# A change to a kernel

A Trainium2 kernel in raw Bass. Each change is traced through the code before it is run; then its result is given, and at the end why.

## The inputs

From the reference program:

~~~python
kernel_name = 'mk_cond_resid_d2_seqx_r8_5a005d'
~~~

The reference program's inputs, by name, type and shape:

~~~text
x: float32 [16, 128, 256]
cond_2048: float32 [16, 256]
L0_cond_W_ih: float32 [256, 768]
L0_cond_W_hh: float32 [256, 768]
L0_cond_b_ih: float32 [768]
L0_cond_b_hh: float32 [768]
L1_cond_ada_w: float32 [256, 1536]
L1_cond_ada_b: float32 [1536]
L1_cond_qkv_w: float32 [256, 6144]
L1_cond_qkv_b: float32 [6144]
L1_cond_out_w: float32 [2048, 256]
L1_cond_out_b: float32 [256]
L1_cond_ffn_w1: float32 [256, 1024]
L1_cond_ffn_b1: float32 [1024]
L1_cond_ffn_w2: float32 [1024, 256]
L1_cond_ffn_b2: float32 [256]
~~~

## The kernel

This version passes the check below. Parts that the changes do not touch are left out, as marked.

~~~python
import concourse.bass as bass
from concourse import mybir
from contextlib import ExitStack
import math
P = 128
B, T, D = 16, 128, 256
KD = D // P
GATES = 3 * D
GM = GATES // P
H, DH = 16, 128
INNER = H * DH
MLP = 4 * D
FM = MLP // P
ADA = 6 * D // P
QUAD = 4
NG = B // QUAD
N = QUAD * T
BS = 8
NBL = T // BS
GB = KD * B
assert BS * B == P
EPS = 1e-6
SCALE = DH ** -0.5
WCOLS = (3 * INNER * KD + H * D + KD * MLP + FM * D)
PB = 4
PC = WCOLS // (NBL * PB)
assert PC * PB * NBL == WCOLS
GK = 32 + 2 * GM
QKV_PIECES = -(-3 * INNER * KD // PC)
HEADS = NG * H
AHEAD = (0, 6, 8, 14)
NA = len(AHEAD)
ITEMS = [(e, n, 1, 0, B, 4, 2 * P) for n in range(NBL - 2) for e in range(NA)]
LAST_ITEMS = {"old": (0, NBL - 2, 1, 0, B, 2, 0), "new": (0, NBL - 1, 1, 0, QUAD, 3, 0), 1: (1, NBL - 2, 2, 0, B, 5, 0),
              "rest": (0, NBL - 1, 1, QUAD, B, 4, 0), 2: (2, NBL - 2, 2, 0, B, 4, 0), 3: (3, NBL - 2, 2, 0, B, 4, 0)}
LAST = {what: len(ITEMS) + i for i, what in enumerate(LAST_ITEMS)}
ITEMS += LAST_ITEMS.values()
WHOLE = [d for d in range(HEADS) if d % H not in AHEAD]
SLOTS = [(which, head) for head in AHEAD for which in range(2)]
SLOTS += [(which, head) for which in range(3) for head in range(H) if (which, head) not in SLOTS]
AHEAD_PIECES = -(-2 * NA * KD * DH // PC)
LAG = 3
TILES = NG * FM
HALF = N // 2
ROWS_AT, BACK_AT = 13, 17
FORWARD, BACK, HIGH = {4: 0, 6: 1}, {11: 0, 12: 1}, {12: 0, 14: 1}
ROW_TILES = {3: (0, 0), 4: (0, 1), 5: (1, 0), 6: (1, 1)}
STATS, CENTRE, MODULATE = {6: 0, 8: 1}, {10: 0, 11: 1}, {12: 0, 14: 1}
VAR = 9
LATER = {4: "rest", 6: 2, 9: 3}
REST_AT, SUM_AT, LOW_AT = 5, 11, 15
AHEAD_PLACE = {0: 0, 2: 1, 4: 2, 6: 3}
SUMS = {4: slice(0, 5), 7: slice(5, BS)}
MOD_FROM = 3
BI, BH, BA, BQ = 0, GM, 2 * GM, 2 * GM + ADA
BV = BQ + 2 * H
BO = BQ + 3 * H
B1 = BO + KD
B2 = B1 + FM
NB = B2 + KD
SH1, SC1, G1, SH2, SC2, G2 = (i * KD for i in range(6))
def build(nc, x, cols_in, cond_rows, gate_rows, W_ih, W_hh, ada_a, ada_r, ada_b, weights, out):
    f32, f16 = mybir.dt.float32, mybir.dt.float16
    ALU, ACT, AX = mybir.AluOpType, mybir.ActivationFunctionType, mybir.AxisListType
    ctx = ExitStack()
    with ctx:
        def sb(name, shape, dt=f32, scope=ctx):
            return scope.enter_context(nc.sbuf_tensor(name, shape, dt))
        def sem(name):
            return ctx.enter_context(nc.semaphore(name))
        ident = sb("ident", [P, P])
        w_hi = sb("w_hi", [P, WCOLS], f16)
        w_lo = sb("w_lo", [P, WCOLS], f16)
# ... lines 74 to 118 left out
        xr2 = sb("xr2", [P, KD, B, T])
        st6 = sb("st6", [P, QUAD, 6])
        part = sb("part", [P, 3, QUAD])
        mean = sb("mean", [P, QUAD])
        msq = sb("msq", [P, QUAD])
        mvar = sb("mvar", [P, QUAD])
        rstd = sb("rstd", [P, QUAD])
        veps = sb("veps", [P, QUAD])
        nat0 = sb("nat0", [P, QUAD, D])
        xn = sb("xn", [P, QUAD, D])
        v_hi = sb("v_hi", [P, 3, N], f16)
        v_lo = sb("v_lo", [P, 3, N], f16)
        pT_hi = sb("pT_hi", [P, QUAD, T], f16)
        pT_lo = sb("pT_lo", [P, QUAD, T], f16)
        aT_hi = sb("aT_hi", [P, 2, N], f16)
        aT_lo = sb("aT_lo", [P, 2, N], f16)
        prob = sb("prob", [P, QUAD, T])
        p_hi = sb("p_hi", [P, N], f16)
        p_lo = sb("p_lo", [P, N], f16)
        mx = sb("mx", [P, QUAD])
        nmx = sb("nmx", [P, QUAD])
        den = sb("den", [P, QUAD])
        rden = sb("rden", [P, QUAD])
        four = sb("four", [P, 4, N], f16)
        bank = [ctx.enter_context(nc.psum_tensor(f"bank{i}", [P, 512], f32)) for i in range(8)]
        wih32, whh32, adaw, adar = (xr[:, :, a:b, :].rearrange("p k n c -> p k (n c)")
                                    for a, b in ((0, 6), (6, 12), (12, 16), (8, 16)))
        yf = xn[:, :, :].rearrange("p j (k t) -> p j k t", k=KD)
        gated = xn[:, :, :].rearrange("p j d -> p (j d)").rearrange("p (k j t) -> p k j t", k=KD, j=QUAD)
        qT_hi, qT_lo, kT_hi, kT_lo = (four[:, i, :] for i in range(4))
        hid_hi, hid_lo = four[:, 0:2, :], four[:, 2:4, :]
# ... lines 150 to 153 left out
        AT_O = KD * 3 * INNER
# ... lines 155 to 159 left out
        w2_hi, w2_lo = (w[:, AT_2:WCOLS].rearrange("p (m c) -> p m c", m=FM) for w in (w_hi, w_lo))
        def sems(names):
            return [sem(n) for n in names.split()]
        stage_in = sems("stage_in0 stage_in1")
# ... lines 164 to 168 left out
         ada_mm, ada_add, ada_ok, piece_hi, piece_lo) = sems(
             "grow_in small_in adaw_in rest_in ident0 ident_ok const_ok zero_ok table_ok state_ok "
             "wih_h wih_l whh_h whh_l gpair0 ghi_ok gpair_ok sel_ok selrz_ok pick_ok rows_mm rows_ok "
             "ada_mm ada_add ada_ok piece_hi piece_lo")
        (r_mm, hn_mm, z_mm, r_ok, z_ok, n_ok, npre_ok, u_ok, hhi_ok, h32_ok, hlo_ok) = sems(
            "r_mm hn_mm z_mm r_ok z_ok n_ok npre_ok u_ok hhi_ok h32_ok hlo_ok")
        xt_hi, xt_lo, xp_lo, qk_mm, qk_h, qk_l = sems("xt_hi xt_lo xp_lo qk_mm qk_h qk_l")
        xr_ok, lb_T, lb_st, lb_ag, lb_ve, lb_r, lb_a, lb_b, lb_B, lb_hi, lb_lo = sems(
            "xr_ok lb_T lb_st lb_ag lb_ve lb_r lb_a lb_b lb_B lb_hi lb_lo")
        (ln_ag, ln_nat, ln_T, ln_st, ln_ve, ln_rstd, ln_xn, ln_B, ln_y, ln_hi, ln_lo) = sems(
            "ln_ag ln_nat ln_T ln_st ln_ve ln_rstd ln_xn ln_B ln_y ln_hi ln_lo")
        (q_mm, k_mm, v_mm, s_mm, a_mm, o_mm, q_h, k_h, v_h, q_l, k_l, v_l, s_mx, s_nm, s_exp, s_rd, s_pn,
         p_h, p_l, p_turn, a_h, a_l, o_gated, o_res) = sems(
             "q_mm k_mm v_mm s_mm a_mm o_mm q_h k_h v_h q_l k_l v_l s_mx s_nm s_exp s_rd s_pn "
             "p_h p_l p_turn a_h a_l o_gated o_res")
        (f_up, f_gelu, f_hi, f_lo, f_down, rest_a, rest_ok, f_out) = sems(
            "f_up f_gelu f_hi f_lo f_down rest_a rest_ok f_out")
        y_out = sem("y_out")
        block = ctx.enter_context(nc.Block())
        halves = (slice(0, GATES // 2), slice(GATES // 2, GATES))
        r_bank, z_bank, n_bank = (bank[0], bank[3]), (bank[1], bank[6]), (bank[2], bank[7])
        r_cols, z_cols = ([ps[:, 0:BS * GB].rearrange("p (t j) -> p t j", t=BS) for ps in pair]
                          for pair in (r_bank, z_bank))
        n_cols = [ps[:, :].rearrange("p (t j s) -> p t j s", t=BS, s=2) for ps in n_bank]
        row_ps, back_ps = bank[5][:, 0:D], bank[5][:, D:2 * D].rearrange("p (k c) -> p k c", k=KD)
        xr_v = xr[:, :, :, :].rearrange("p k n (b t) -> p k b n t", b=B)
        flat_prob = prob[:, :, :].rearrange("p j t -> p (j t)")
        def ahead_place(item, part):
            e, n, blocks, b0, b1, at, col = ITEMS[item]
            width = blocks * BS * (b1 - b0)
            ps = bank[at][:, col + part * width:col + (part + 1) * width].rearrange("p (b t) -> p b t", b=b1 - b0)
            return ps, slice(b0, b1), slice(n * BS, (n + blocks) * BS)
        def a_late(d):
            return d < HEADS - 1 and (d % H in AHEAD or (d + 1) % H in AHEAD)
        def whole_before(d):
            return sum(w < d for w in WHOLE)
        def tall_bank(d, which):
            return bank[which + (6 if d == WHOLE[1] else 0)]
        def down_bank(g, k):
            return bank[4 + k if g % 2 else 3 - 3 * k]
        def up_bank(t):
            return bank[(0, 1, 4, 2)[t] if t < 4 else 1 + t % 2]
        def by_block(ap):
            return ap.rearrange("p j (n t) -> p j n t", t=BS)
        @block.sync
        def _(sp):
            def load_x(n):
                sp.dma_start(x32[:, n % 4, :, :], x[n, :, :, :]).then_inc(x_in[n % 4], 16)
            def load_pieces(r):
                sp.dma_start(stage[:, r % 2, :], weights[:, r * PB * PC:(r + 1) * PB * PC]).then_inc(stage_in[r % 2], 16)
            sp.dma_start(grow[:, :], gate_rows).then_inc(grow_in, 16)
            load_x(0)
            sp.dma_start(small[:, :], cols_in).then_inc(small_in, 16)
            sp.wait_ge(whh_in[0], 16)
            load_x(1)
            sp.wait_ge(whh_in[1], 16)
            sp.dma_start(adaw[:, :, :], ada_a).then_inc(adaw_in, 16)
            sp.dma_start(condR[:, :, :], cond_rows).then_inc(adaw_in, 16)
            sp.dma_start(adab[:, :], ada_b[0:2 * D].unsqueeze(0).broadcast_to([P, 2 * D])).then_inc(adaw_in, 16)
            load_pieces(0)
            load_x(2)
            for r in range(NBL - 1):
                if r > 0:
                    sp.wait_ge(piece_lo, r * PB)
                load_pieces(r + 1)
                if r + 3 < NBL:
                    if r > 0:
                        sp.wait_ge(xr_ok, 2 * r)
                    load_x(r + 3)
                if r == 1:
                    sp.wait_ge(wih_l, 2 * KD)
                    sp.wait_ge(whh_l, 2 * KD)
                    sp.wait_ge(rows_mm, 2)
                    sp.dma_start(adar, ada_r).then_inc(rest_in, 16)
            def turn(d):
                for half_ok, src, dst in ((p_h, p_hi, pT_hi), (p_l, p_lo, pT_lo)):
                    sp.wait_ge(half_ok, d + 1)
                    if d > 0:
                        sp.wait_ge(a_mm, d)
                    sp.dma_start_transpose(dst[:, :, :], src[:, :]).then_inc(p_turn, 16)
            for d in range(HEADS):
                turn(d)
            for g in range(NG - 1):
                sp.wait_ge(f_out, g * QUAD + QUAD)
                quad = slice(g * QUAD, (g + 1) * QUAD)
                sp.dma_start(out[:, :, quad, :], xr2[:, :, quad, :]).then_inc(y_out, 16)
            for j in range(QUAD):
                sp.wait_ge(f_out, (NG - 1) * QUAD + j + 1)
                b = (NG - 1) * QUAD + j
                sp.dma_start(out[:, :, b, :], xr2[:, :, b, :]).then_inc(y_out, 16)
            sp.wait_ge(y_out, 16 * (NG - 1 + QUAD))
        @block.gpsimd
        def _(pool):
# ... lines 262 to 278 left out
            def piece_low(j, t1):
                pool.wait_ge(piece_hi, j + 1)
                pool.wait_ge(hlo_ok, t1 + 1)
                r, i = j // PB, j % PB
                gtt(w_lo[:, j * PC:(j + 1) * PC], stage[:, r % 2, i * PC:(i + 1) * PC], w_hi[:, j * PC:(j + 1) * PC], sub
                    ).then_inc(piece_lo, 1)
            def rows_rstd(n):
                pool.wait_ge(lb_ve, n + 1)
                gtt(rsb[:, :], veb[:, :], nhalf[:, 0:1], ALU.pow).then_inc(lb_r, 1)
            def x_low(n):
                pool.wait_ge(xt_hi, n + 1)
                gtt(xb_lo[:, n % 2, :, :], x32[:, n % 4, :, :], xb_hi[:, n % 2, :, :], sub).then_inc(xp_lo, 1)
            pool.wait_ge(const_ok, 1)
            for r in range(NBL):
# ... lines 293 to 296 left out
                if r < NBL - 2:
                    pool.wait_ge(hlo_ok, t0 + (4 if r > 0 else 5))
                    x_low(r + 2)
                late = 0 if r > 0 else 1
# ... lines 301 to 305 left out
            def norm_rstd(g):
                pool.wait_ge(ln_ve, g + 1)
                gtt(rstd[:, :], veps[:, :], nhalf[:, 0:QUAD], ALU.pow).then_inc(ln_rstd, 1)
            def behind_max(d):
                pool.wait_ge(s_nm, d)
            def norm_low(g, k):
                pool.wait_ge(ln_hi, 2 * g + 2)
                quad = slice(g * QUAD, (g + 1) * QUAD)
                gtt(y_lo[:, k, quad, :], yf[:, :, k, :], y_hi[:, k, quad, :], sub).then_inc(ln_lo, 1)
            def bias_rest(g, k):
                quad = slice(g * QUAD, (g + 1) * QUAD)
                pool.wait_ge(o_res, KD * (g + 1))
                gtt(xr_v[:, k, quad, :, :], xr_v[:, k, quad, :, :],
                    by_block(gb2[:, k, quad].unsqueeze(2).broadcast_to([P, QUAD, T])), add).then_inc(rest_a, 1)
            def sum_rest(g, k):
                quad = slice(g * QUAD, (g + 1) * QUAD)
                pool.wait_ge(rest_a, g * KD + k + 1)
                gtt(xr_v[:, k, quad, :, :], xr_v[:, k, quad, :, :], by_block(xr2[:, k, quad, :]), add
                    ).then_inc(rest_ok, 1)
# ... lines 325 to 344 left out
        def _(pe):
            def product(ps, w, a, start, stop):
                mm = nc.tensor.matmul
                mm(ps, w[0], a[0], start=start, stop=False, skip_group_check=True)
                mm(ps, w[1], a[0], start=False, stop=False, skip_group_check=True)
                return mm(ps, w[0], a[1], start=False, stop=stop, skip_group_check=True)
            def x_bias(n):
                for ps, at, width in ((r_bank, 0, GB), (z_bank, GB, GB), (n_bank, 2 * GB, 2 * GB)):
                    nc.tensor.matmul(ps[n % 2][:, 0:BS * width], gpair[:, :],
                                     pick[:, at:at + width].unsqueeze(1).broadcast_to([GK, BS, width]), start=True,
                                     stop=False, skip_group_check=True)
            def gate_cols(n, m):
                c = slice(m % 2 * B, (m % 2 + 1) * B)
                return (r_cols[n % 2][:, :, c], z_cols[n % 2][:, :, c], n_cols[n % 2][:, :, c, 1])[m // 2]
            def x_products(n, order):
                for m, k, i in order:
                    w, a = ((wih_hi, xb_hi), (wih_lo, xb_hi), (wih_hi, xb_lo))[i]
                    nc.tensor.matmul(gate_cols(n, m), w[:, k, m * P:(m + 1) * P], a[:, n % 2, k, :], start=False,
                                     stop=False, skip_group_check=True)
            def rows_T(n):
                pe.wait_ge(xr_ok, 2 * (n + 1))
                if 0 <= n - MOD_FROM < (ADA - G1) // 2:
                    pe.wait_ge(ada_add, 2 * (n - MOD_FROM + 1))
                for k in range(KD):
                    mm = nc.tensor.transpose(row_ps[:, k * P:(k + 1) * P], xr[:, k, n, :], ident[:, :])
                mm.then_inc(lb_T, 1)
            def rows_back(n):
                pe.wait_ge(lb_b, n + 1)
                for k in range(KD):
                    mm = nc.tensor.transpose(back_ps[:, k, :], rb[:, k * P:(k + 1) * P], ident[:, :])
                mm.then_inc(lb_B, 1)
            def row_modulation(half, k):
                mm = nc.tensor.matmul(bank[5 - half][:, 0:D], condR[:, k, :],
                                      adaw[:, k, half * D:(half + 1) * D], start=(k == 0), stop=(k == KD - 1))
                if k == KD - 1:
                    mm.then_inc(rows_mm, 1)
            def modulation(m):
                for k in range(KD):
                    mm = nc.tensor.matmul(bank[5][:, m % 2 * B:(m % 2 + 1) * B], adar[:, k, (m - G1) * P:(m - G1 + 1) * P], condT[:, k, :],
                                          start=(k == 0), stop=(k == KD - 1))
                mm.then_inc(ada_mm, 1)
# ... lines 386 to 390 left out
            for k in range(KD):
                for half in range(2):
                    pe.wait_ge(wih_l, 2 * k + half + 1)
                    x_products(0, [(m, k, i) for m in range(half * GM // 2, (half + 1) * GM // 2) for i in range(3)])
            before = slice(0, T - BS)
            early, middle, last = slice(0, T - 2 * BS), slice(T - 2 * BS, T - BS), slice(T - BS, T)
            def tall_parts(order, d, which, t):
                n = SLOTS.index((which, d))
                ps = tall_bank(d, which)[:, :].rearrange("p (j t) -> p j t", j=QUAD)[:, :, t]
                for k, i in order:
                    w, y = ((wq_hi, y_hi), (wq_lo, y_hi), (wq_hi, y_lo))[i]
                    mm = nc.tensor.matmul(ps, w[:, n, k, :], y[:, k, 0:QUAD, t], start=t.start == 0 and (k, i) == (0, 0),
                                          stop=(k, i) == (KD - 1, 2), skip_group_check=True)
                return mm
            def ahead(item, parts=(0, 1)):
                e = ITEMS[item][0]
                for part in parts:
                    ps, b, t = ahead_place(item, part)
                    if part == 0:
                        pe.wait_ge(lb_lo, t.stop // BS)
                        if 0 < item < LAST["old"]:
                            pe.wait_ge(qk_l, item)
                        elif item == LAST["rest"]:
                            pe.wait_ge(qk_l, LAST["old"])
                        elif item > LAST["rest"]:
                            pe.wait_ge(qk_l, item)
                    w = SLOTS.index((part, AHEAD[e]))
                    for k in range(KD):
                        mm = product(ps, (wq_hi[:, w, k, :], wq_lo[:, w, k, :]), (y_hi[:, k, b, t], y_lo[:, k, b, t]),
                                     k == 0, k == KD - 1)
                    if part == 1:
                        mm.then_inc(qk_mm, 1)
# ... lines 423 to 426 left out
                def high(m0):
                    for m in range(2):
                        for k in range(KD):
                            for half in (whh_hi, whh_lo):
                                nc.tensor.matmul(out(m0 + m), half[:, k, (m0 + m) * P:(m0 + m + 1) * P],
                                                 h_hi[:, k * B:(k + 1) * B, 1], start=False, stop=False,
                                                 skip_group_check=True)
                def low(m0):
                    for m in range(2):
                        for k in range(KD):
                            mm = nc.tensor.matmul(out(m0 + m), whh_hi[:, k, (m0 + m) * P:(m0 + m + 1) * P],
                                                  h_lo[:, k * B:(k + 1) * B], start=False, stop=k == KD - 1,
                                                  skip_group_check=True)
                    return mm
                def out(m):
                    c = slice(m % 2 * B, (m % 2 + 1) * B)
                    return (r_cols[r % 2][:, s, c], z_cols[r % 2][:, s, c], n_cols[r % 2][:, s, c, 0])[m // 2]
# ... lines 444 to 453 left out
                    low(2).then_inc(z_mm, 1)
                    return
                pe.wait_ge(hhi_ok, t1)
                high(0)
                high(4)
                pe.wait_ge(hlo_ok, t1)
                low(0).then_inc(r_mm, 1)
                low(4).then_inc(hn_mm, 1)
                high(2)
                low(2).then_inc(z_mm, 1)
            products = [(m, k, i) for m in range(GM) for k in range(KD) for i in range(3)]
            share = (0, 0, 7, 9, 22, 25, 31, 32, 36)
            share_0 = (0, 0, 12, 20, 23, 26, 29, 32, 36)
            share_1 = (0, 5, 10, 14, 19, 23, 28, 32, 36)
            for r in range(NBL):
                for s in range(BS):
                    gru_step(r, s)
                    if s == 0 and r > 0:
                        if r == 1:
                            pe.wait_ge(rows_ok, 2)
                        elif r == 2:
                            pe.wait_ge(piece_lo, AHEAD_PIECES)
                        if r > 1:
                            ahead(NA * (r - 2))
                        rows_T(r - 1)
                    elif s == 5 and r > 0:
                        rows_back(r - 1)
                    if 0 <= r - MOD_FROM < (ADA - G1) // 2 and s == 7:
                        pe.wait_ge(rest_in, 16)
                        pe.wait_ge(lb_lo, r)
                        for i in range(2):
                            modulation(G1 + 2 * (r - MOD_FROM) + i)
                    if r < NBL - 1:
                        if s == (1 if r > 1 else 0):
                            x_bias(r + 1)
                            if r > 0:
                                pe.wait_ge(xp_lo, r)
                        elif s == 1 and r == 0:
                            pe.wait_ge(xt_lo, 2)
                        now = share_0 if r == 0 else share_1 if r == 1 else share
                        x_products(r + 1, products[now[s]:now[s + 1]])
                    if r > 1 and s > 0 and s in AHEAD_PLACE:
                        ahead(NA * (r - 2) + AHEAD_PLACE[s])
                    elif s == 7 and r == NBL - 1:
                        ahead(LAST["old"])
                    if r == 0 and s in ROW_TILES:
                        if s == 3:
                            pe.wait_ge(adaw_in, 48)
                        row_modulation(*ROW_TILES[s])
                    elif r == NBL - 1:
                        if s == 1:
                            pe.wait_ge(piece_lo, QKV_PIECES)
# ... lines 506 to 516 left out
            def norm_rows(g):
                pe.wait_ge(o_res, KD * (g + 1))
                pe.wait_ge(ln_y, 2 * g)
                for j in range(QUAD):
                    for k in range(KD):
                        at = (j % 2 * KD + k) * P
                        mm = nc.tensor.transpose(bank[6 + j // 2][:, at:at + P], xr2[:, k, g * QUAD + j, :], ident[:, :])
                    if j % 2:
                        mm.then_inc(ln_T, 1)
            def norm_back(g):
                pe.wait_ge(ln_xn, 2 * g + 2)
                for j in range(QUAD):
                    for k in range(KD):
                        at = (j % 2 * KD + k) * P
                        mm = nc.tensor.transpose(bank[6 + j // 2][:, at:at + P], xn[:, j, k * P:(k + 1) * P], ident[:, :])
                    if j % 2:
                        mm.then_inc(ln_B, 1)
            def pair_rows(g, pair):
                pe.wait_ge(o_res, KD * (g + 1))
                if pair:
                    pe.wait_ge(ln_nat, 2 * g + 1)
                elif g > 0:
                    pe.wait_ge(ln_y, 2 * g)
                for i in range(2 * KD):
                    mm = nc.tensor.transpose(bank[4][:, i * P:(i + 1) * P], xr2[:, i % KD, g * QUAD + 2 * pair + i // KD, :],
                                             ident[:, :])
                mm.then_inc(ln_T, 1)
            def pair_back(g, pair):
                pe.wait_ge(ln_xn, 2 * g + pair + 1)
                if pair:
                    pe.wait_ge(ln_y, 2 * g + 1)
                else:
                    pe.wait_ge(ln_nat, 2 * g + 2)
                for i in range(2 * KD):
                    k = i % KD
                    mm = nc.tensor.transpose(bank[4][:, i * P:(i + 1) * P], xn[:, 2 * pair + i // KD, k * P:(k + 1) * P],
                                             ident[:, :])
                mm.then_inc(ln_B, 1)
            def project_out(d):
                g, head = d // H, d % H
                pe.wait_ge(a_l, d + 1)
                for k in range(KD):
                    if g > 0 and head == 0:
                        pe.wait_ge(o_gated, KD * (g - 1) + k + 1)
                    w = slice(head * D + k * P, head * D + (k + 1) * P)
                    mm = product(bank[6 + k][:, :], (wo_hi[:, w], wo_lo[:, w]), (aT_hi[:, d % 2, :], aT_lo[:, d % 2, :]),
                                 head == 0, head == H - 1)
                if head == H - 1:
                    mm.then_inc(o_mm, 1)
            def tall(d, which, free, ready):
                g, head = d // H, d % H
                pe.wait_ge(free, 1 if d == WHOLE[2] else whole_before(d))
                w = SLOTS.index((which, head))
                for k in range(KD):
                    mm = product(bank[which][:, :], (wq_hi[:, w, k, :], wq_lo[:, w, k, :]),
                                 (y_hi[:, k, g * QUAD:(g + 1) * QUAD, :], y_lo[:, k, g * QUAD:(g + 1) * QUAD, :]),
                                 k == 0, k == KD - 1)
                mm.then_inc(ready, 1)
            def queries(d):
                tall(d, 0, q_l, q_mm)
            def keys(d):
                tall(d, 1, k_l, k_mm)
# ... lines 579 to 600 left out
                if d > 0:
                    pe.wait_ge(s_exp, d)
                for j in range(QUAD):
                    c = slice(j * T, (j + 1) * T)
                    if head in AHEAD:
                        e, b = AHEAD.index(head), g * QUAD + j
                        q, k = (tuple(half[:, e, part, b, :] for half in (qk_hi, qk_lo)) for part in range(2))
                    else:
                        q, k = (qT_hi[:, c], qT_lo[:, c]), (kT_hi[:, c], kT_lo[:, c])
                    mm = product(bank[3][:, c], q, k, j == 0, True)
                mm.then_inc(s_mm, 1)
            def attend(d):
                pe.wait_ge(p_turn, 32 * (d + 1))
                if d == 0:
                    pe.wait_ge(qk_l, LAST[1] + 1)
                if d > 0:
                    pe.wait_ge(a_l, d)
                for j in range(QUAD):
                    c = slice(j * T, (j + 1) * T)
                    mm = product(bank[5][:, c], (v_hi[:, d % 3, c], v_lo[:, d % 3, c]),
                                 (pT_hi[:, j, :], pT_lo[:, j, :]), j == 0, True)
                mm.then_inc(a_mm, 1)
            def up(t):
                g, m = t // FM, t % FM
                quad = slice(g * QUAD, (g + 1) * QUAD)
                if m == 0:
                    pe.wait_ge(ln_lo, KD * (g + 1))
                if t == 2:
                    pe.wait_ge(ln_y, 2 * (NG - 1))
                elif t == 3:
                    pe.wait_ge(v_l, HEADS)
                elif t > 3:
                    pe.wait_ge(f_gelu, t - 1)
                w = slice(m * P, (m + 1) * P)
                for k in range(KD):
                    mm = product(up_bank(t)[:, :], (w1_hi[:, k, w], w1_lo[:, k, w]),
                                 (y_hi[:, k, quad, :], y_lo[:, k, quad, :]), k == 0, k == KD - 1)
                mm.then_inc(f_up, 1)
            def down(t):
# ... lines 640 to 651 left out
                mm.then_inc(f_down, 1)
            def down_half(m, k, half):
                w, c = slice(k * P, (k + 1) * P), slice(half * HALF, (half + 1) * HALF)
                return product(bank[4 + 2 * half + k][:, 0:HALF], (w2_hi[:, m, w], w2_lo[:, m, w]),
                               (hid_hi[:, m % 2, c], hid_lo[:, m % 2, c]), m == 0, m == FM - 1)
            def last_down():
                for half in range(2):
                    pe.wait_ge(f_lo, TILES + half)
                    for k in range(KD):
                        mm = down_half(FM - 1, k, half)
                    mm.then_inc(f_down, 1)
# ... lines 663 to 734 left out
        def _(act):
# ... lines 736 to 739 left out
            def x_high(n):
                act.wait_ge(x_in[n % 4], (n // 4 + 1) * 16)
                nc.scalar.activation(xb_hi[:, n % 2, :, :], x32[:, n % 4, :, :], copy).then_inc(xt_hi, 1)
            def y_high(n):
                act.wait_ge(lb_B, n + 1)
                nc.scalar.activation(y_hi[:, :, :, n * BS:(n + 1) * BS],
                                     back_ps.rearrange("p k (b t) -> p k b t", b=B), copy).then_inc(lb_hi, 1)
            def modulation_out(m):
                act.wait_ge(ada_mm, (m - G1) // 2 * 2 + 2)
                nc.scalar.activation(ada[:, m, :], bank[5][:, m % 2 * B:(m % 2 + 1) * B], ident_f, bias=bT[:, BA + m:BA + m + 1]).then_inc(ada_add, 1)
            def piece_high(j):
                r, i = j // PB, j % PB
                if i == 0:
                    act.wait_ge(stage_in[r % 2], (r // 2 + 1) * 16)
                nc.scalar.activation(w_hi[:, j * PC:(j + 1) * PC], stage[:, r % 2, i * PC:(i + 1) * PC], copy
                                     ).then_inc(piece_hi, 1)
            def ahead_high(item):
                e = ITEMS[item][0]
                act.wait_ge(qk_mm, item + 1)
                for part in range(2):
                    ps, b, t = ahead_place(item, part)
                    at = BQ + part * H + AHEAD[e]
                    op = nc.scalar.activation(qk_hi[:, e, part, b, t], ps, ident_f, bias=bT[:, at:at + 1])
                op.then_inc(qk_h, 1)
            act.wait_ge(zero_ok, 1)
            nc.scalar.activation(zg[:, :], zr[:, :, 0], ACT.Sigmoid).then_inc(table_ok, 1)
            def gate_high(hi, full, landed, done, k, c):
                act.wait_ge(landed[k], 16)
                nc.scalar.activation(hi[:, k, c], full[:, k, c], copy).then_inc(done, 1)
            x_high(0)
            for k in range(KD):
# ... lines 771 to 775 left out
            for r in range(NBL):
                for s in range(BS):
                    t1 = r * BS + (s + 1)
                    act.wait_ge(r_mm, t1)
                    nc.scalar.activation(zr[:, :, 1], r_cols[r % 2][:, s, :], ACT.Sigmoid).then_inc(r_ok, 1)
                    act.wait_ge(z_mm, t1)
                    nc.scalar.activation(zg[:, :], z_cols[r % 2][:, s, :], ACT.Sigmoid).then_inc(z_ok, 1)
                    nc.scalar.activation(zz[:, :, 1], z_cols[r % 2][:, s, :], ACT.Sigmoid, scale=-1.0)
                    act.wait_ge(npre_ok, t1)
                    nc.scalar.activation(nu[:, :, 0], npre[:, :, 1], ACT.Tanh).then_inc(n_ok, 1)
                    if r == 0 and s == 0:
# ... lines 787 to 802 left out
            ahead_high(LAST["new"])
            def norm_high(g, half):
                act.wait_ge(ln_y, 2 * g + half + 1)
                two = slice(2 * half, 2 * half + 2)
                b = slice(g * QUAD + 2 * half, g * QUAD + 2 * half + 2)
                nc.scalar.activation(y_hi[:, :, b, :].rearrange("p k j t -> p j k t"), yf[:, two, :, :], copy
                                     ).then_inc(ln_hi, 1)
            def gate_out(g, k, seqs=range(QUAD)):
                act.wait_ge(o_mm, g + 1)
                if g > 0:
                    act.wait_ge(ln_lo, KD * g)
                for j in seqs:
                    b = g * QUAD + j
                    op = nc.scalar.activation(gated[:, k, j, :], bank[6 + k][:, j * T:(j + 1) * T], ident_f,
                                              bias=gbo[:, k, b:b + 1], scale=ada[:, G1 + k, b:b + 1])
                if seqs[-1] == QUAD - 1:
                    op.then_inc(o_gated, 1)
            def norm_copy(g, pair):
                act.wait_ge(ln_T, 2 * g + pair + 1)
                nc.scalar.activation(nat0[:, 2 * pair:2 * pair + 2, :], bank[4][:, :].rearrange("p (j d) -> p j d", j=2),
                                     copy).then_inc(ln_nat, 1)
            def prob_high(d):
                act.wait_ge(s_pn, d + 1)
                if d > 0:
                    act.wait_ge(p_turn, 32 * d)
                nc.scalar.activation(p_hi[:, :], flat_prob, copy).then_inc(p_h, 1)
            def softmax(d):
                act.wait_ge(s_nm, d + 1)
                if d > 0:
                    act.wait_ge(p_l, d)
                for j in range(QUAD):
                    op = nc.scalar.activation(prob[:, j, :], bank[3][:, j * T:(j + 1) * T], ACT.Exp,
                                              bias=nmx[:, j:j + 1], scale=SCALE, accum_out=den[:, j:j + 1])
                op.then_inc(s_exp, 1)
            def query_high(d):
                act.wait_ge(q_mm, whole_before(d) + 1)
                if d > 1:
                    act.wait_ge(s_mm, d)
                nc.scalar.activation(qT_hi[:, :], tall_bank(d, 0)[:, :], ident_f,
                                     bias=bT[:, BQ + d % H:BQ + d % H + 1]).then_inc(q_h, 1)
            def key_high(d):
                act.wait_ge(k_mm, whole_before(d) + 1)
                nc.scalar.activation(kT_hi[:, :], tall_bank(d, 1)[:, :], ident_f,
                                     bias=bT[:, BQ + H + d % H:BQ + H + d % H + 1]).then_inc(k_h, 1)
            def value_high(d):
                act.wait_ge(v_mm, d + 1)
                nc.scalar.activation(v_hi[:, d % 3, :], bank[2][:, :], copy).then_inc(v_h, 1)
            def attend_high(d):
                act.wait_ge(a_mm, d + 1)
                nc.scalar.activation(aT_hi[:, d % 2, :], bank[5][:, :], ident_f,
                                     bias=bT[:, BV + d % H:BV + d % H + 1]).then_inc(a_h, 1)
            def feed_forward(t, parts=(slice(0, N),)):
                a = t % 2
                act.wait_ge(f_up, t + 1)
                if t > 1:
                    act.wait_ge(f_lo, t - 1)
                    act.wait_ge(f_down, t - 1)
                for i, c in enumerate(parts):
                    nc.scalar.activation(hf[:, a, c], up_bank(t)[:, c], ACT.Gelu,
                                         bias=bT[:, B1 + t % FM:B1 + t % FM + 1]).then_inc(f_gelu, 1)
                    act.wait_ge(f_gelu, t + i + 1)
                    nc.scalar.activation(hid_hi[:, a, c], hf[:, a, c], copy).then_inc(f_hi, 1)
            query_high(1)
            key_high(1)
# ... lines 867 to 921 left out
        def _(dve):
# ... lines 923 to 927 left out
            def spread(src, n):
                return src.unsqueeze(2).broadcast_to([P, n, B])
# ... lines 930 to 935 left out
            def gate_low(lo, full, hi, high, done, k, c, no):
                dve.wait_ge(high, no)
                tt(lo[:, k, c], full[:, k, c], hi[:, k, c], ALU.subtract).then_inc(done, 1)
            def x_low(n):
                dve.wait_ge(xt_hi, n + 1)
                tt(xb_lo[:, n % 2, :, :], x32[:, n % 4, :, :], xb_hi[:, n % 2, :, :], ALU.subtract).then_inc(xt_lo, 1)
# ... lines 942 to 954 left out
            def rows_sum(n, t):
                dve.wait_ge(h32_ok, n * BS + t.stop)
                tt(xr[:, :, n, :].rearrange("p k (b t) -> p k b t", b=B)[:, :, :, t],
                   x32[:, n % 4, :, :].rearrange("p k (t b) -> p k b t", b=B)[:, :, :, t],
                   hs[:, n % 2, t, :, 1].rearrange("p t (k b) -> p k b t", b=B), ALU.add).then_inc(xr_ok, 1)
            def rows_stats(n):
                dve.wait_ge(lb_T, n + 1)
                nc.vector.bn_stats(stb[:, :], row_ps).then_inc(lb_st, 1)
            def rows_var(n):
                dve.wait_ge(lb_st, n + 1)
                nc.vector.bn_aggr(mvb[:, :], stb[:, :]).then_inc(lb_ag, 1)
                dve.wait_ge(lb_ag, n + 1)
                nc.vector.tensor_scalar_add(veb[:, :], mvb[:, 1:2], EPS).then_inc(lb_ve, 1)
            def rows_scale(n):
                dve.wait_ge(lb_ag, n + 1)
                dve.wait_ge(rows_ok, 2)
                stt(ra[:, :], row_ps, mvb[:, 0:1], scale_rows[:, :], ALU.subtract, ALU.mult).then_inc(lb_a, 1)
            def rows_shift(n):
                dve.wait_ge(lb_a, n + 1)
                dve.wait_ge(lb_r, n + 1)
                stt(rb[:, :], ra[:, :], rsb[:, :], shift_rows[:, :], ALU.mult, ALU.add).then_inc(lb_b, 1)
            def y_low(n):
                dve.wait_ge(lb_hi, n + 1)
                at = slice(n * BS, (n + 1) * BS)
                tt(y_lo[:, :, :, at], back_ps.rearrange("p k (b t) -> p k b t", b=B), y_hi[:, :, :, at],
                   ALU.subtract).then_inc(lb_lo, 1)
            def row_modulation(half):
                dve.wait_ge(rows_mm, half + 1)
                if half == 0:
                    tt(shift_rows[:, :], bank[5][:, 0:D], adab[:, 0:D], ALU.add).then_inc(rows_ok, 1)
                else:
                    stt(scale_rows[:, :], bank[4][:, 0:D], 1.0, adab[:, D:2 * D], ALU.add, ALU.add
                        ).then_inc(rows_ok, 1)
            def modulation_gates():
                dve.wait_ge(ada_add, ADA - G1)
                nc.vector.tensor_scalar_add(ada[:, SC2:SC2 + KD, :], ada[:, SC2:SC2 + KD, :], 1.0).then_inc(ada_ok, 1)
                for dst, gate_tile, bias in ((gbo, G1, BO), (gb2, G2, B2)):
                    tt(dst[:, :, :], ada[:, gate_tile:gate_tile + KD, :], spread(bT[:, bias:bias + KD], KD), ALU.mult
                       ).then_inc(ada_ok, 1)
            def ahead_low(item, parts=(0, 1)):
                e = ITEMS[item][0]
                dve.wait_ge(qk_h, item + 1)
                for part in parts:
                    ps, b, t = ahead_place(item, part)
                    at = BQ + part * H + AHEAD[e]
                    op = stt(qk_lo[:, e, part, b, t], ps, bT[:, at:at + 1], qk_hi[:, e, part, b, t], ALU.add, ALU.subtract)
                    if part == 1:
                        op.then_inc(qk_l, 1)
            row_work = {0: rows_stats, 1: rows_var, 2: rows_scale, 3: rows_shift, 5: y_low}
            for r in range(NBL):
                for s in range(BS):
# ... lines 1006 to 1013 left out
                    before = hs[:, 1 - r % 2, BS - 1, :, 1] if s == 0 else hs[:, r % 2, s - 1, :, 1]
                    tt(nu[:, :, 1], zg[:, :], before, ALU.mult).then_inc(u_ok, 1)
                    dve.wait_ge(u_ok, t1)
                    dve.wait_ge(n_ok, t1)
# ... lines 1018 to 1023 left out
                    dve.wait_ge(h32_ok, t1)
                    tt(h_lo[:, :], hs[:, r % 2, s, :, 1], h_hi[:, :, 1], ALU.subtract).then_inc(hlo_ok, 1)
                    if r > 0 and s in row_work:
                        row_work[s](r - 1)
# ... lines 1028 to 1042 left out
            def rows(g, j):
                return nat0[:, j, :] if g < NG - 1 else bank[6 + j // 2][:, j % 2 * D:(j % 2 + 1) * D]
            def norm_stats(g, pair):
                if g < NG - 1:
                    dve.wait_ge(ln_nat, 2 * g + pair + 1)
                else:
                    dve.wait_ge(ln_T, 2 * g + pair + 1)
                for j in (2 * pair, 2 * pair + 1):
                    nc.vector.bn_stats(st6[:, j, :], rows(g, j)).then_inc(ln_st, 1)
            def norm_var(g):
                dve.wait_ge(ln_st, g * QUAD + QUAD)
                even_mean, even_m2, odd_mean, odd_m2 = (st6[:, :, i] for i in (1, 2, 4, 5))
                tt(part[:, 0, :], even_mean, odd_mean, ALU.add).then_inc(ln_ag, 1)
                tt(part[:, 1, :], even_mean, odd_mean, ALU.subtract).then_inc(ln_ag, 1)
                tt(part[:, 2, :], even_m2, odd_m2, ALU.add).then_inc(ln_ag, 1)
                dve.wait_ge(ln_ag, g * 6 + 3)
                ts(mean[:, :], part[:, 0, :], 0.5, None, ALU.mult).then_inc(ln_ag, 1)
                stt(msq[:, :], part[:, 1, :], 0.25, part[:, 1, :], ALU.mult, ALU.mult).then_inc(ln_ag, 1)
                ts(mvar[:, :], part[:, 2, :], 1.0 / D, EPS, ALU.mult, ALU.add).then_inc(ln_ag, 1)
                dve.wait_ge(ln_ag, g * 6 + 6)
                tt(veps[:, :], msq[:, :], mvar[:, :], ALU.add).then_inc(ln_ve, 1)
            def norm_scale(g, pair):
                dve.wait_ge(ln_rstd, g + 1)
                for j in (2 * pair, 2 * pair + 1):
                    op = ts(xn[:, j, :], rows(g, j), mean[:, j:j + 1], rstd[:, j:j + 1],
                            ALU.subtract, ALU.mult)
                op.then_inc(ln_xn, 1)
            def norm_modulate(g, pair):
                dve.wait_ge(ln_B, 2 * g + pair + 1)
                if g > 0:
                    dve.wait_ge(ln_lo, KD * g)
                turned = bank[4] if g < NG - 1 else bank[6 + pair]
                for i in range(2 * KD):
                    j, k = 2 * pair + i // KD, i % KD
                    b = g * QUAD + j
                    op = ts(yf[:, j, k, :], turned[:, i * P:(i + 1) * P], ada[:, SC2 + k, b:b + 1],
                            ada[:, SH2 + k, b:b + 1], ALU.mult, ALU.add)
                op.then_inc(ln_y, 1)
            def score_max(d):
                dve.wait_ge(s_mm, d + 1)
                nc.vector.reduce_max(mx[:, :], bank[3][:, :].rearrange("p (j s) -> p j s", j=QUAD),
                                     AX.X).then_inc(s_mx, 1)
                dve.wait_ge(s_mx, d + 1)
                nc.vector.tensor_scalar_mul(nmx[:, :], mx[:, :], -SCALE).then_inc(s_nm, 1)
            def value_low(d):
                dve.wait_ge(v_h, d + 1)
                tt(v_lo[:, d % 3, :], bank[2][:, :], v_hi[:, d % 3, :], ALU.subtract).then_inc(v_l, 1)
            def prob_low(d):
                dve.wait_ge(p_h, d + 1)
                tt(p_lo[:, :], flat_prob, p_hi[:, :], ALU.subtract).then_inc(p_l, 1)
            def softmax(d):
                dve.wait_ge(s_exp, d + 1)
                nc.vector.reciprocal(rden[:, :], den[:, :]).then_inc(s_rd, 1)
                dve.wait_ge(s_rd, d + 1)
                tt(prob[:, :, :], prob[:, :, :], rden[:, :].unsqueeze(2).broadcast_to([P, QUAD, T]),
                   ALU.mult).then_inc(s_pn, 1)
            def query_low(d):
                dve.wait_ge(q_h, whole_before(d) + 1)
                stt(qT_lo[:, :], tall_bank(d, 0)[:, :], bT[:, BQ + d % H:BQ + d % H + 1], qT_hi[:, :], ALU.add,
                    ALU.subtract).then_inc(q_l, 1)
            def key_low(d):
                dve.wait_ge(k_h, whole_before(d) + 1)
                stt(kT_lo[:, :], tall_bank(d, 1)[:, :], bT[:, BQ + H + d % H:BQ + H + d % H + 1], kT_hi[:, :], ALU.add,
                    ALU.subtract).then_inc(k_l, 1)
            def attend_low(d):
                dve.wait_ge(a_h, d + 1)
                stt(aT_lo[:, d % 2, :], bank[5][:, :], bT[:, BV + d % H:BV + d % H + 1], aT_hi[:, d % 2, :], ALU.add,
                    ALU.subtract).then_inc(a_l, 1)
            def residual(g, k):
                quad = slice(g * QUAD, (g + 1) * QUAD)
                dve.wait_ge(o_gated, KD * g + k + 1)
                tt(by_block(xr2[:, k, quad, :]), by_block(gated[:, k, :, :]), xr_v[:, k, quad, :, :], ALU.add
                   ).then_inc(o_res, 1)
            def feed_forward(t, parts=(slice(0, N),)):
                for i, c in enumerate(parts):
                    dve.wait_ge(f_hi, t + i + 1)
                    tt(hid_lo[:, t % 2, c], hf[:, t % 2, c], hid_hi[:, t % 2, c], ALU.subtract).then_inc(f_lo, 1)
            def sum_group(g, seqs):
                dve.wait_ge(f_down, (g + 1) * FM + (seqs[0] // 2 if g == NG - 1 else 0))
                dve.wait_ge(rest_ok, KD * (g + 1))
                for j in seqs:
# ... lines 1124 to 1215 left out
def kernel(**inputs):
# ... lines 1217 to 1224 left out
    def by_partition(w):
        return w.reshape(-1, P, w.shape[-1]).transpose(1, 0, 2)
# ... lines 1227 to 1249 left out
    for name, value in host.items():
        v = _np.ascontiguousarray(value)
        arrays[f"in_{name}"] = v
        args.append(nc.dram_tensor(f"in_{name}", v.shape, mybir.dt.from_np(v.dtype), kind="ExternalInput").ap())
    args.append(nc.dram_tensor("out", (P, KD, B, T), mybir.dt.float32, kind="ExternalOutput").ap())
# ... lines 1255 to 1259 left out
~~~

## The check

Each version is built for the chip and then run in the instruction-level simulator with its race detector on. The run must end, and the outputs must be finite and agree with the reference within bounds. A version can fail by a data race, a semaphore race, a deadlock, NaN or inf, wrong values, a read of memory that it has not written, or a refusal by the build. The simulator fills memory that was never written with NaN and refuses most reads of bytes that still belong to an earlier tile.

## Change 1, to the kernel above

~~~diff
--- before.py
+++ after.py
@@ -47,6 +47,7 @@
 ROW_TILES = {3: (0, 0), 4: (0, 1), 5: (1, 0), 6: (1, 1)}
 STATS, CENTRE, MODULATE = {6: 0, 8: 1}, {10: 0, 11: 1}, {12: 0, 14: 1}
 VAR = 9
+TWO_FROM = 10
 LATER = {4: "rest", 6: 2, 9: 3}
 REST_AT, SUM_AT, LOW_AT = 5, 11, 15
 AHEAD_PLACE = {0: 0, 2: 1, 4: 2, 6: 3}
@@ -128,13 +129,11 @@
         xn = sb("xn", [P, QUAD, D])
         v_hi = sb("v_hi", [P, 3, N], f16)
         v_lo = sb("v_lo", [P, 3, N], f16)
-        pT_hi = sb("pT_hi", [P, QUAD, T], f16)
-        pT_lo = sb("pT_lo", [P, QUAD, T], f16)
+        pT0 = sb("pT0", [P, 2, N], f16)
         aT_hi = sb("aT_hi", [P, 2, N], f16)
         aT_lo = sb("aT_lo", [P, 2, N], f16)
         prob = sb("prob", [P, QUAD, T])
-        p_hi = sb("p_hi", [P, N], f16)
-        p_lo = sb("p_lo", [P, N], f16)
+        p0 = sb("p0", [P, 2, N], f16)
         mx = sb("mx", [P, QUAD])
         nmx = sb("nmx", [P, QUAD])
         den = sb("den", [P, QUAD])
@@ -178,9 +177,9 @@
         (ln_ag, ln_nat, ln_T, ln_st, ln_ve, ln_rstd, ln_xn, ln_B, ln_y, ln_hi, ln_lo) = sems(
             "ln_ag ln_nat ln_T ln_st ln_ve ln_rstd ln_xn ln_B ln_y ln_hi ln_lo")
         (q_mm, k_mm, v_mm, s_mm, a_mm, o_mm, q_h, k_h, v_h, q_l, k_l, v_l, s_mx, s_nm, s_exp, s_rd, s_pn,
-         p_h, p_l, p_turn, a_h, a_l, o_gated, o_res) = sems(
+         p_h, p_l, p_even, p_odd, a_h, a_l, o_gated, o_res) = sems(
              "q_mm k_mm v_mm s_mm a_mm o_mm q_h k_h v_h q_l k_l v_l s_mx s_nm s_exp s_rd s_pn "
-             "p_h p_l p_turn a_h a_l o_gated o_res")
+             "p_h p_l p_even p_odd a_h a_l o_gated o_res")
         (f_up, f_gelu, f_hi, f_lo, f_down, rest_a, rest_ok, f_out) = sems(
             "f_up f_gelu f_hi f_lo f_down rest_a rest_ok f_out")
         y_out = sem("y_out")
@@ -200,6 +199,16 @@
             return ps, slice(b0, b1), slice(n * BS, (n + blocks) * BS)
         def a_late(d):
             return d < HEADS - 1 and (d % H in AHEAD or (d + 1) % H in AHEAD)
+        p_bufs, pT_bufs = ([(first[:, 0, :], first[:, 1, :]), (w_hi[:, at:at + N], w_lo[:, at:at + N])]
+                           for first, at in ((p0, 0), (pT0, N)))
+        def p_parts(d):
+            return p_bufs[d % 2 if d > TWO_FROM else 0]
+        def pT_parts(d):
+            return [half.rearrange("p (j t) -> p j t", j=QUAD) for half in pT_bufs[d % 2 if d > TWO_FROM else 0]]
+        def turned(d):
+            return (p_even, p_odd)[d % 2], 32 * (d // 2 + 1)
+        def p_before(d):
+            return d if d <= TWO_FROM else d - 1
         def whole_before(d):
             return sum(w < d for w in WHOLE)
         def tall_bank(d, which):
@@ -241,11 +250,11 @@
                     sp.wait_ge(rows_mm, 2)
                     sp.dma_start(adar, ada_r).then_inc(rest_in, 16)
             def turn(d):
-                for half_ok, src, dst in ((p_h, p_hi, pT_hi), (p_l, p_lo, pT_lo)):
+                for half_ok, src, dst in zip((p_h, p_l), p_parts(d), pT_parts(d)):
                     sp.wait_ge(half_ok, d + 1)
                     if d > 0:
-                        sp.wait_ge(a_mm, d)
-                    sp.dma_start_transpose(dst[:, :, :], src[:, :]).then_inc(p_turn, 16)
+                        sp.wait_ge(a_mm, p_before(d))
+                    sp.dma_start_transpose(dst, src).then_inc((p_even, p_odd)[d % 2], 16)
             for d in range(HEADS):
                 turn(d)
             for g in range(NG - 1):
@@ -463,6 +472,7 @@
                 low(2).then_inc(z_mm, 1)
             products = [(m, k, i) for m in range(GM) for k in range(KD) for i in range(3)]
             share = (0, 0, 7, 9, 22, 25, 31, 32, 36)
+            share_m = (0, 0, 7, 10, 24, 27, 33, 36, 36)
             share_0 = (0, 0, 12, 20, 23, 26, 29, 32, 36)
             share_1 = (0, 5, 10, 14, 19, 23, 28, 32, 36)
             for r in range(NBL):
@@ -490,7 +500,7 @@
                                 pe.wait_ge(xp_lo, r)
                         elif s == 1 and r == 0:
                             pe.wait_ge(xt_lo, 2)
-                        now = share_0 if r == 0 else share_1 if r == 1 else share
+                        now = share_0 if r == 0 else share_1 if r == 1 else share_m if 0 <= r - MOD_FROM < (ADA - G1) // 2 else share
                         x_products(r + 1, products[now[s]:now[s + 1]])
                     if r > 1 and s > 0 and s in AHEAD_PLACE:
                         ahead(NA * (r - 2) + AHEAD_PLACE[s])
@@ -610,7 +620,7 @@
                     mm = product(bank[3][:, c], q, k, j == 0, True)
                 mm.then_inc(s_mm, 1)
             def attend(d):
-                pe.wait_ge(p_turn, 32 * (d + 1))
+                pe.wait_ge(*turned(d))
                 if d == 0:
                     pe.wait_ge(qk_l, LAST[1] + 1)
                 if d > 0:
@@ -618,7 +628,7 @@
                 for j in range(QUAD):
                     c = slice(j * T, (j + 1) * T)
                     mm = product(bank[5][:, c], (v_hi[:, d % 3, c], v_lo[:, d % 3, c]),
-                                 (pT_hi[:, j, :], pT_lo[:, j, :]), j == 0, True)
+                                 [half[:, j, :] for half in pT_parts(d)], j == 0, True)
                 mm.then_inc(a_mm, 1)
             def up(t):
                 g, m = t // FM, t % FM
@@ -824,8 +834,8 @@
             def prob_high(d):
                 act.wait_ge(s_pn, d + 1)
                 if d > 0:
-                    act.wait_ge(p_turn, 32 * d)
-                nc.scalar.activation(p_hi[:, :], flat_prob, copy).then_inc(p_h, 1)
+                    act.wait_ge(*turned(p_before(d) - 1))
+                nc.scalar.activation(p_parts(d)[0], flat_prob, copy).then_inc(p_h, 1)
             def softmax(d):
                 act.wait_ge(s_nm, d + 1)
                 if d > 0:
@@ -1089,7 +1099,7 @@
                 tt(v_lo[:, d % 3, :], bank[2][:, :], v_hi[:, d % 3, :], ALU.subtract).then_inc(v_l, 1)
             def prob_low(d):
                 dve.wait_ge(p_h, d + 1)
-                tt(p_lo[:, :], flat_prob, p_hi[:, :], ALU.subtract).then_inc(p_l, 1)
+                tt(p_parts(d)[1], flat_prob, p_parts(d)[0], ALU.subtract).then_inc(p_l, 1)
             def softmax(d):
                 dve.wait_ge(s_exp, d + 1)
                 nc.vector.reciprocal(rden[:, :], den[:, :]).then_inc(s_rd, 1)
~~~

### Trace

1. The hunks in order.
 - `TWO_FROM = 10` is added.
 - `pT_hi/pT_lo` become `pT0 [P,2,N]`, and `p_hi/p_lo` become `p0 [P,2,N]`.
 - Semaphore `p_turn` becomes `p_even` and `p_odd`.
 - `p_bufs/pT_bufs` get a second pair inside `w_hi/w_lo`, at columns 0:512 (p) and 512:1024 (pT). Helpers `p_parts`, `pT_parts`, `turned` and `p_before` are added.
 - `turn` uses these buffers, waits `a_mm >= p_before(d)`, and increments by parity.
 - `share_m` regroups gate products for r = 3..6.
 - `attend`, `prob_high` and `prob_low` move to the new buffers and waits.

2. Space and shapes. `p0` holds 2*512*2 = 2048 B per partition, as `p_hi` plus `p_lo` did; `pT0` likewise. Nothing grows. WCOLS = 12288 + 4096 + 2048 + 2048 = 20480, so columns 0:1024 lie inside both weight tensors. The names resolve: the comprehension reads `p0`, `pT0`, `w_hi`, `w_lo`, all created earlier. `turned` is also a local in `norm_modulate`; the assignment there shadows the helper only inside that function, which does not call it.

3. Transpose operands. The source is [128,512] f16. The destination is [128,4,128] after `rearrange("p (j t) -> p j t")`, the same shape as the old `dst[:, :, :]`. Starts inside the tensors are 0 or 1024 B, so relative offsets are multiples of 32 B. Dim 0 still steps one row of the tensor. The Trainium skill asks for 2-byte data, an SBUF destination, a partition count that is a multiple of 16, and an HWDGE issuer; SP with f16 and 128 partitions meets these. All transposes in the printed code come from SP, so no second transposing stream is added.

4. Who still needs `w[:, 0:1024]`? `SLOTS` begins with (0,0),(1,0),(0,6),(1,6), each KD*DH = 256 columns; `AHEAD_PIECES` counts 2*NA*KD*DH = 2048 columns, which agrees with the ahead slots coming first. The range 0:1024 is therefore e=0 and e=1. Heads 0 and 6 are in AHEAD, so their scores come from `qk_hi/qk_lo` in all four groups and `tall` never reads those slots. The remaining readers are `ahead` items with e 0 or 1, the latest being "rest" and item 1. Value slots (which=2) come far later.

5. Are those reads finished before the first overwrite at d=11? `scores` for head 8 (d=8) uses all 128 time steps of e=2 for its four sequences, which item 2 completes. `elif item > LAST["rest"]: pe.wait_ge(qk_l, item)` makes item 2 wait until "rest" has gone through Act and DVE. So "rest" precedes `scores(8)`, and `attend(0)` itself waits for `qk_l, LAST[1] + 1`. The write at d=11 is in `prob_high(11)`, behind `s_pn >= 12`, hence behind s_exp 12, s_nm 12 and s_mm 12. TensorE matmuls complete in program order, so the reads are finished. `prob_low(11)` waits for p_h 12 and `turn(11)` for p_h and p_l 12, both behind the same chain. The original weight writes (Act into w_hi, GpSimd into w_lo) precede PE through `piece_lo`, and the same chain carries that order to DVE and SP.

6. The p buffers. For d = 1..10, `prob_high(d)` waits `turned(d-1)`: d=1 waits p_even 32, d=10 waits p_odd 160, a full turn of the same buffer pair. d=11 writes the w pair and waits `turned(9)`, while turn 10 may still read `p0`; the memory is disjoint. d=12 writes `p0`, p_before = 11, and waits `turned(10)` = p_even 192: six even turns 0,2,4,6,8,10 at 32 each, exact. d=13 waits `turned(11)` = p_odd 192. d=63 waits `turned(61)` = p_odd 992. DVE writes the low half only after p_h of the same d, so it inherits these waits. DVE's read of the high half at d precedes the next write to that pair, since Act `softmax(d+1)` waits p_l d+1.

7. The pT buffers. turn(10) waits a_mm 10, so attend(9) has read `pT0`. turn(11) waits a_mm 10 and writes the w pair. turn(12) waits a_mm 11, so attend(10) is done with `pT0`. turn(13) waits a_mm 12, so attend(11) is done with the w pair. turn(63) waits 62, attend(61) done, the same parity. The alternation is safe at both ends.

8. Can another turn's increments satisfy a semaphore wait early? With one semaphore, turns d and d+1 in flight together could fill each other's count, the hazard the Trainium skill describes for a semaphore shared between in-flight DMAs. Here the overlapping turns have different parity. The next turn of the same parity, d+2, waits a_mm d+1, which comes after attend(d) passed its wait; it also needs p_h d+3, which comes after `prob_high(d+2)` passed `turned(d)`. In the early phase turn(d+1) already waits a_mm d+1. Within one turn the hi and lo DMAs share the semaphore, but every wait asks for the full 32. No early satisfaction remains.

9. Does the looser wait remove an order that something else used? `prob` is guarded by `act.wait_ge(p_l, d)`, `den` through the same chain, bank 5 by a_l, and qT by s_mm. For `v_hi[:, d % 3]` and `aT_hi[:, d % 2]`, the writers wait on v_mm and a_mm; their protection is PE program order between `values(d)` and `attend(d-3)`, and between `attend(d)` and `project_out(d-2)`. That loop and `values` are left out, so the order cannot be read, but the diff does not alter it. The old `prob_high(d)` implied only attend(d-2) done; whether the v slots leaned on it is not visible. Any later alias of the w columns is likewise not printed.

10. Deadlock? Each changed wait needs an equal or earlier event than before, so no new cycle can form.

11. `share_m`. ADA = 12 and G1 = 4, so r = 3..6. The nine bounds 0,0,7,10,24,27,33,36,36 cover all 36 products once, with s=7 empty. The first products still come at s=1, after `x_bias(r+1)` and `xp_lo >= r`. `xb_lo` for n=r+1 is x_low number r, counting from n=2, so it is ready. Products only move earlier within the same r, and the banks of parity (r+1)%2 last served block r-1. Accumulation order is unchanged. Closed.

12. `attend` passes a two-element list as `a`; `product` uses only `a[0]` and `a[1]`, each [128,128] f16. Legal, with the same arithmetic.

13. Weighing: no fault follows from the printed lines. The riskiest access is the write of p and pT over the weight columns from d=11, closed by the `qk_l` wait on items above "rest" plus the s_mm to s_pn chain. The residual risk is the hidden PE order for `v_hi` and hidden aliases. The forecast is that the version passes.

Verdict before the run: it passes the check (chance of passing: 87 in 100).

### Result

The version passed the check. It also gave the right result on a Trainium2 chip.

## Why change 1 passed

A near version failed with a semaphore race:

~~~text
SemaphoreRace: SP (I-187) increments semaphore 195:p_turn from 352 to 368 and is not ordered after PE (I-8274)'s wait for it >= 352, which can be met by SP (I-181) (incremented it to 336), SP (I-184) (incremented it to 352) and also by SP (I-184) (incremented it to 352) and this update: on hardware the wait may pass after either.
~~~

From that version to this one:

~~~diff
--- before.py
+++ after.py
@@ -178,7 +178,7 @@
             "ln_ag ln_nat ln_T ln_st ln_ve ln_rstd ln_xn ln_B ln_y ln_hi ln_lo")
         (q_mm, k_mm, v_mm, s_mm, a_mm, o_mm, q_h, k_h, v_h, q_l, k_l, v_l, s_mx, s_nm, s_exp, s_rd, s_pn,
-         p_h, p_l, p_turn, a_h, a_l, o_gated, o_res) = sems(
+         p_h, p_l, p_even, p_odd, a_h, a_l, o_gated, o_res) = sems(
              "q_mm k_mm v_mm s_mm a_mm o_mm q_h k_h v_h q_l k_l v_l s_mx s_nm s_exp s_rd s_pn "
-             "p_h p_l p_turn a_h a_l o_gated o_res")
+             "p_h p_l p_even p_odd a_h a_l o_gated o_res")
         (f_up, f_gelu, f_hi, f_lo, f_down, rest_a, rest_ok, f_out) = sems(
             "f_up f_gelu f_hi f_lo f_down rest_a rest_ok f_out")
@@ -206,4 +206,6 @@
         def pT_parts(d):
             return [half.rearrange("p (j t) -> p j t", j=QUAD) for half in pT_bufs[d % 2 if d > TWO_FROM else 0]]
+        def turned(d):
+            return (p_even, p_odd)[d % 2], 32 * (d // 2 + 1)
         def p_before(d):
             return d if d <= TWO_FROM else d - 1
@@ -253,5 +255,5 @@
                     if d > 0:
                         sp.wait_ge(a_mm, p_before(d))
-                    sp.dma_start_transpose(dst, src).then_inc(p_turn, 16)
+                    sp.dma_start_transpose(dst, src).then_inc((p_even, p_odd)[d % 2], 16)
             for d in range(HEADS):
                 turn(d)
@@ -619,5 +621,5 @@
                 mm.then_inc(s_mm, 1)
             def attend(d):
-                pe.wait_ge(p_turn, 32 * (d + 1))
+                pe.wait_ge(*turned(d))
                 if d == 0:
                     pe.wait_ge(qk_l, LAST[1] + 1)
@@ -833,5 +835,5 @@
                 act.wait_ge(s_pn, d + 1)
                 if d > 0:
-                    act.wait_ge(p_turn, 32 * p_before(d))
+                    act.wait_ge(*turned(p_before(d) - 1))
                 nc.scalar.activation(p_parts(d)[0], flat_prob, copy).then_inc(p_h, 1)
             def softmax(d):
~~~

The riskiest point is the first overlap. `p_before(11)` is 10, so on `a_mm` `turn(11)` waits only for 10 and can issue before `attend(10)` has passed its wait.

In the near version all turns added to `p_turn`. Eleven turns of 32 give 352, which is what `attend(10)` waited for, and the message names an increment from 352 to 368, likely the high half of turn 11. Nothing ordered it behind PE's wait or behind turn 10's increments, so the wait could be met with turn 11's increment counted in. The Trainium skill's DMA page gives the rule: engines of one DMA finish independently, and two DMAs in flight on one semaphore can fill each other's count. That could let PE read unfinished `pT` data; this harm was not run.

`return (p_even, p_odd)[d % 2], 32 * (d // 2 + 1)` puts turn 10 on `p_even` (192) and turn 11 on `p_odd`. The next even turn, 12, waits for `a_mm` 11, hence for `attend(10)`, and for `p_h` 13, hence for `prob_high(12)`, which passed `turned(10)`. Both waiters are therefore through before `p_even` rises again. The early turns were already serialised by `a_mm` d.

The trace in hindsight. The forecast was right. Step 8 decided it: opposite parity for overlapping turns, and the next turn of one parity held behind both waiters. Recounted: `turned(9)` is 160, `turned(10)` and `turned(11)` are 192, `turned(61)` is 992, and WCOLS is 20480. Step 5 leaned on the unseen place of `scores(8)` after item 2 (the end of the body of `scores` is printed, its first lines and its calls are not); step 9 left the order of `values` open because those lines are left out. The simulator pass shows no race over the reused weight columns or `v_hi` in that check; the correct chip run agrees but does not by itself prove the ordering.

To carry over. When a second buffer lets two DMA transfers overlap and a wait asks for the count of one of them without the other, check that their completion counts are also separate, and that the next transfer on each semaphore is issued only after every waiter for the previous count has passed, or after the increments that those waiters count.
